# A change to a kernel

A Trainium2 kernel in Tile for eight cores. Each change is traced through the code before it is run; then its result is given, and at the end why.

## The inputs

From the reference program:

~~~python
kernel_name = 'mk_vit_tower_d1_tok_img512_r4_93eed6'
~~~

The reference program's inputs, by name, type and shape, before any split over the cores:

~~~text
x: bfloat16 [16, 3, 96, 96]
L0_tok_w: bfloat16 [128, 768]
L0_tok_b: bfloat16 [128]
L0_attn_w_q_u: bfloat16 [128, 512]
L0_attn_w_k_u: bfloat16 [128, 512]
L0_attn_w_v_u: bfloat16 [128, 512]
L0_attn_w_q_c: bfloat16 [128, 512]
L0_attn_w_k_c: bfloat16 [128, 512]
L0_attn_w_v_c: bfloat16 [128, 512]
L0_attn_w_out: bfloat16 [512, 128]
L0_ffn_Wg: bfloat16 [128, 8]
L0_ffn_W1: bfloat16 [8, 128, 512]
L0_ffn_b1: bfloat16 [8, 512]
L0_ffn_W2: bfloat16 [8, 512, 128]
L0_ffn_b2: bfloat16 [8, 128]
~~~

## The kernel

This version passes the check below.

~~~python
import concourse.bass as bass
from concourse import mybir
BF = mybir.dt.bfloat16
F32 = mybir.dt.float32
U32 = mybir.dt.uint32
ACT = mybir.ActivationFunctionType
ALU = mybir.AluOpType
AX = mybir.AxisListType
NEG = -1.0e30
EPS = 1e-5
EPS_HI = 0.0179443359375
EPS_LO = -5.5789947509765625e-05
def input_shard_spec():
    return {"x": (("core_a", "core_b", "hbm"), None, None, None)}
def kernel(tc, ins, outs):
    nc = tc.nc
    with (
        tc.sbuf_pool(name="sb", bufs=1) as sb,
        tc.psum_pool(name="ps", bufs=1) as ps,
        tc.manual_schedule(),
    ):
        _body(tc, nc, ins, outs, sb, ps)
def _body(tc, nc, ins, outs, sb, ps):
    x = ins["x"]
    out = outs[0]
    PE, DVE, AC, PL, SP = nc.tensor, nc.vector, nc.scalar, nc.gpsimd, nc.sync
    def f2(t):
        return t.rearrange("p a b -> p (a b)")
    def S(name, shape, dt=BF):
        return sb.tile(shape, dt, name=name)
    def P(name, shape, bank, dt=F32):
        return ps.tile(shape, dt, name=name, offset=bank * 2048)
    def mm(o, l, r, start, stop):
        PE.matmul(o, l, r, start=start, stop=stop, skip_group_check=True)
    w_sb = S("w_sb", [128, 784])
    x_sb = S("x_sb", [64, 12, 96])
    SP.dma_start(out=w_sb[:, 0:768], in_=ins["L0_tok_w"][:, :])
    xv = x[:, :, :, :].rearrange("b c (hp ph) w -> c b ph hp w", ph=16)
    ones1 = S("ones1", [128, 128])
    DVE.memset(ones1[:], 1.0)
    DVE.memset(x_sb[32:64].rearrange("p a b -> p (a b)").bitcast(U32), 0x3F803F80)
    def load_x(e, c, b):
        e.dma_start(out=x_sb[16 * c:16 * c + 16, 6 * b:6 * b + 6, :], in_=xv[c, b])
    load_x(AC, 0, 0)
    load_x(SP, 1, 0)
    load_x(AC, 2, 0)
    load_x(SP, 1, 1)
    load_x(AC, 2, 1)
    AC.preload_act_table_set("natural_log_exp_and_others")
    wts = {}
    for nme in ["k_u", "q_u", "v_u", "q_c", "k_c", "v_c"]:
        wts[nme] = S("w" + nme, [128, 512])
        SP.dma_start(out=wts[nme][:], in_=ins["L0_attn_w_" + nme][:, :])
    wo = S("wo", [128, 4, 128])
    SP.dma_start(out=wo[:], in_=ins["L0_attn_w_out"][:, :].rearrange("(c p) e -> p c e", p=128))
    w1 = S("w1", [128, 8, 512])
    w2 = S("w2", [128, 32, 128])
    w1v = ins["L0_ffn_W1"][:, :, :].rearrange("e d f -> d e f")
    w2v = ins["L0_ffn_W2"][:, :, :].rearrange("e (fb f) d -> f (e fb) d", f=128)
    for hlf in range(2):
        SP.dma_start(out=w1[:, 4 * hlf:4 * hlf + 4, :], in_=w1v[:, 4 * hlf:4 * hlf + 4, :])
    for hlf in range(2):
        SP.dma_start(out=w2[:, 16 * hlf:16 * hlf + 16, :], in_=w2v[:, 16 * hlf:16 * hlf + 16, :])
    ident = S("ident", [128, 128])
    cmat = S("cmat", [128, 129])
    onesm = S("onesm", [128, 128])
    zero1 = S("zero1", [128, 1])
    maskc = S("maskc", [128, 4, 36])
    masks = S("masks", [128, 4, 36])
    maska = S("maska", [128, 36])
    maskr = S("maskr", [128, 36])
    a_bd = S("a_bd", [128, 8, 128])
    p_bd = S("p_bd", [128, 8, 72])
    vT = S("vT", [128, 4, 2, 64])
    sq = S("sq", [128, 2, 64])
    b1t = S("b1t", [128, 128])
    b2t = S("b2t", [128, 128])
    two72 = S("two72", [128, 72])
    sel = S("sel", [128, 32, 144])
    epst = S("epst", [128, 1], F32)
    wg = S("wg", [128, 8])
    mhalf = S("mhalf", [72, 1], F32)
    PL.memset(mhalf[:], -0.5)
    DVE.memset(zero1[:], 0.0)
    DVE.memset(w_sb[:, 768:784], 0.0)
    DVE.memset(cmat[:, 128:129], 1.0 / 128)
    DVE.memset(epst[:], EPS)
    DVE.memset(onesm[:], 1.0 / 128)
    DVE.memset(sq[:], 0.0)
    PL.affine_select(
        out=ident[:], in_=ones1[:], pattern=[[-1, 128]], compare_op=ALU.is_equal,
        fill=0.0, base=0, channel_multiplier=1,
    )
    PL.dma_start(out=w_sb[:, 768:769], in_=ins["L0_tok_b"][:].unsqueeze(1))
    load_x(PL, 0, 1)
    DVE.tensor_scalar(cmat[:, 0:128], ident[:], 1.0 / 128, None, ALU.subtract)
    mrs = S("mrs", [128, 72])
    epsr = S("epsr", [128, 1])
    DVE.memset(mrs[:], 0.0)
    DVE.memset(epsr[:], 0.0)
    DVE.memset(epsr[0:1], EPS_HI)
    DVE.memset(epsr[32:33], EPS_LO)
    DVE.memset(a_bd[:], 0.0)
    DVE.memset(p_bd[:], 0.0)
    DVE.memset(vT[:], 0.0)
    for im in range(2):
        sl = slice(64 * im, 64 * im + 64)
        PL.affine_select(
            out=masks[sl], in_=zero1[sl].unsqueeze(1).broadcast_to([64, 4, 36]),
            pattern=[[0, 4], [-1, 36]], compare_op=ALU.is_gt, fill=NEG, base=0, channel_multiplier=1,
        )
    for im in range(2):
        sl = slice(64 * im, 64 * im + 64)
        PL.affine_select(
            out=maska[sl], in_=ones1[sl, 0:36], pattern=[[1, 36]], compare_op=ALU.is_ge,
            fill=0.0, base=0, channel_multiplier=-1,
        )
    for im in range(2):
        sl = slice(64 * im, 64 * im + 64)
        PL.affine_select(
            out=maskc[sl], in_=zero1[sl].unsqueeze(1).broadcast_to([64, 4, 36]),
            pattern=[[0, 4], [-1, 36]], compare_op=ALU.is_ge, fill=NEG, base=0, channel_multiplier=1,
        )
    PL.memset(b1t[:], 0.0)
    PL.memset(b2t[:], 0.0)
    PL.memset(two72[:], 2.0)
    PL.dma_start(out=wg[:], in_=ins["L0_ffn_Wg"][:, :])
    PL.dma_start(out=b1t[0:32, :], in_=ins["L0_ffn_b1"][:, :].rearrange("e (fb f) -> (e fb) f", f=128))
    PL.dma_start(out=b2t[0:8, :], in_=ins["L0_ffn_b2"][:, :])
    ndum = [0]
    def warm(n, bank):
        dm = P(f"dm{ndum[0]}", [128, 128], bank)
        ndum[0] += 1
        for _ in range(n):
            mm(dm[:], ones1[:], ones1[:], True, True)
    warm(20, 7)
    wT = S("wT", [64, 16, 129])
    wview = w_sb[:, :].rearrange("e (m q) -> e q m", q=16)
    qord = list(range(2, 16)) + [0, 1]
    g0 = 0
    for g, gn in enumerate([3, 3, 3, 3, 2, 2]):
        qs = qord[g0:g0 + gn]
        g0 += gn
        pw = P(f"pwT{g}", [64, 3, 129], g)
        for j, q in enumerate(qs):
            mm(pw[0:49, j, :], wview[:, q], cmat[:], True, True)
        dst = wT[0:49, qs[0]:qs[0] + len(qs), :]
        if g % 2 == 0:
            DVE.tensor_copy(dst, pw[0:49, 0:len(qs)])
        else:
            AC.copy(dst, pw[0:49, 0:len(qs)])
    xq = x_sb[:, :, :].rearrange("p bh (wp q) -> p q (bh wp)", q=16)
    hT = P("hT", [128, 72], 6)
    for i, q in enumerate(qord):
        mm(hT[:], wT[0:49, q, 0:128], xq[0:49, q], i == 0, i == 15)
    hc = S("hc", [128, 72])
    sqv = sq[:, :, 0:36]
    AC.activation(sqv, hT[:].rearrange("p (a b) -> p a b", a=2), ACT.Square)
    DVE.tensor_copy(hc[:], hT[:])
    hlo = S("hlo", [128, 72])
    DVE.tensor_tensor(hlo[:], hT[:], hc[:], ALU.subtract)
    warm(7, 7)
    pj = {}
    def proj(nme, bank):
        pt = P("p" + nme, [128, 4, 72], bank)
        for blk in range(4):
            mm(pt[:, blk, :], wts[nme][:, 128 * blk:128 * blk + 128], hc[:], True, True)
        pj[nme] = pt
    varp = P("varp", [128, 73], 4)
    mm(varp[:, 0:72], onesm[:], sqv, True, True)
    mm(varp[:, 72:73], sq[:].rearrange("p a b -> p (a b)"), onesm[:, 0:1], True, True)
    proj("k_u", 0)
    proj("q_u", 2)
    proj("v_u", 1)
    proj("q_c", 5)
    proj("k_c", 6)
    lnv = S("lnv", [128, 73], F32)
    rst = S("rst", [128, 73], F32)
    AC.activation(lnv[:], varp[:], ACT.Ln, bias=epst[:])
    AC.activation(rst[:], lnv[:], ACT.Exp, scale=-0.5)
    rcol = rst[:, 72:73]
    qk = {n: S("s" + n, [128, 4, 72]) for n in ["k_u", "q_u", "v_u", "q_c", "k_c"]}
    rb = rst[:, 0:72].unsqueeze(1).broadcast_to([128, 4, 72])
    DVE.tensor_scalar(qk["k_u"][:], pj["k_u"][:], 1.0 / 16, None, ALU.mult)
    DVE.tensor_tensor(qk["q_u"][:], pj["q_u"][:], rb, ALU.mult)
    AC.copy(qk["v_u"][:], pj["v_u"][:])
    AC.preload_act_table_set("exp_and_others")
    PL.tensor_scalar(maskr[:], maska[:], rcol, None, ALU.mult)
    wos = S("wos", [128, 4], F32)
    womn = S("womn", [128, 4])
    wt64 = S("wt64", [128, 4, 64], F32)
    wt32 = S("wt32", [128, 4, 32], F32)
    PL.tensor_tensor(wt64[:], wo[:, :, 0:64], wo[:, :, 64:128], ALU.add)
    PL.tensor_tensor(wt32[:], wt64[:, :, 0:32], wt64[:, :, 32:64], ALU.add)
    PL.tensor_copy(sel[:], ident[:, 0:32].unsqueeze(2).broadcast_to([128, 32, 144]))
    DVE.tensor_tensor(qk["q_c"][:], pj["q_c"][:], rb, ALU.mult)
    DVE.tensor_tensor(qk["k_c"][:], pj["k_c"][:], rb, ALU.mult)
    wgc = S("wgc", [128, 8])
    wgp = P("wgp", [128, 8], 3)
    mm(wgp[:], cmat[:, 0:128], wg[:], True, True)
    DVE.tensor_copy(wgc[:], wgp[:])
    def scores(p, hp, lname, rname, start):
        for hh in range(4):
            for im in range(2):
                mm(
                    p[64 * im:64 * im + 36, 36 * hh:36 * hh + 36],
                    qk[lname][64 * hp:64 * hp + 64, hh, 36 * im:36 * im + 36],
                    qk[rname][64 * hp:64 * hp + 64, hh, 36 * im:36 * im + 36],
                    start, True,
                )
    sg = P("sg", [128, 2, 512], 0)
    for hp in range(2):
        mm(sg[:, hp, 0:144], ident[:], f2(masks[:]), True, False)
    for hp in range(2):
        scores(sg[:, hp, :], hp, "k_u", "q_u", False)
    aps = []
    for hp, bank in ((0, 2), (1, 4)):
        a = P(f"ap{hp}", [128, 144], bank)
        scores(a, hp, "v_u", "q_c", True)
        aps.append(a)
    th = S("th", [128, 2, 4, 36])
    for hp in range(2):
        AC.activation(f2(th[:, hp]), sg[:, hp, 0:144], ACT.Tanh, scale=rcol)
    for hp in range(2):
        for im in range(2):
            sl = slice(64 * im, 64 * im + 36)
            DVE.tensor_tensor(
                a_bd[sl, 4 * hp:4 * hp + 4, 64 * im:64 * im + 36],
                aps[hp][sl].rearrange("p (b c) -> p b c", b=4),
                maskr[sl].unsqueeze(1).broadcast_to([36, 4, 36]),
                ALU.mult,
            )
    wog = S("wog", [128, 4, 9])
    DVE.tensor_reduce(wos[:], wt32[:], AX.X, ALU.add)
    DVE.tensor_scalar(womn[:], wos[:], -1.0 / 128, None, ALU.mult)
    DVE.tensor_scalar(wog[:, :, 8], wos[:], 1.0 / 128, None, ALU.mult)
    scp = []
    def causal(hp, bank):
        p = P(f"sc{hp}", [128, 144], bank)
        scp.append(p)
        mm(p[:], ident[:], f2(maskc[:]), True, False)
        scores(p, hp, "q_c", "k_c", False)
    causal(0, 6)
    wotp = P("wotp", [128, 4, 128], 7)
    for hh in range(4):
        mm(wotp[:, hh, :], wo[:, hh, :], ident[:], True, True)
    proj("v_c", 3)
    sus = []
    for hp, bank in ((0, 5), (1, 4)):
        su = P(f"su{hp}", [128, 4, 36], bank)
        for hh in range(4):
            mm(su[:, hh, :], a_bd[:, 4 * hp + hh, :], ones1[:, 0:36], True, False)
            mm(su[:, hh, :], a_bd[:, 4 * hp + hh, :], th[:, hp, hh, :], False, True)
        sus.append(su)
    causal(1, 2)
    t2 = S("t2", [128, 2, 144], F32)
    for hp in range(2):
        AC.activation(t2[:, hp], f2(sus[hp][:]), ACT.Tanh, scale=1.0 / 32)
    AC.copy(vT[:, :, :, 0:36], pj["v_c"][:].rearrange("p a (b c) -> p a b c", b=2))
    woT = S("woT", [128, 4, 128])
    AC.copy(woT[:], wotp[:])
    warm(4, 1)
    vw = S("vw", [128, 8, 128])
    vwps = []
    def vhead(hp, hh):
        return vT[64 * hp:64 * hp + 64, hh].rearrange("p a b -> p (a b)")
    def vout(hp):
        vwp = P(f"vwp{hp}", [128, 4, 128], hp)
        vwps.append(vwp)
        for hh in range(4):
            sl = slice(64 * hp, 64 * hp + 64)
            mm(vwp[:, hh, :], vhead(hp, hh), wo[sl, hh, :], True, False)
            mm(vwp[:, hh, :], vhead(hp, hh), womn[sl, hh:hh + 1].broadcast_to([64, 128]), False, True)
    vout(0)
    misc = P("misc", [128, 104], 4)
    for hh in range(4):
        mm(misc[:, 8 * hh:8 * hh + 8], woT[:, hh, :], wgc[:], True, True)
    for i, q in enumerate(qord):
        mm(misc[0:1, 32:104], wT[0:49, q, 128:129], xq[0:49, q], i == 0, i == 15)
    vout(1)
    AC.copy(wog[:, :, 0:8], misc[:, 0:32].rearrange("p (a b) -> p a b", b=8))
    vwg = S("vwg", [128, 8, 9])
    vgps = []
    for hp, bank in ((0, 6), (1, 5)):
        vgp = P(f"vgp{hp}", [128, 4, 9], bank)
        vgps.append(vgp)
        for hh in range(4):
            mm(vgp[:, hh, :], vhead(hp, hh), wog[64 * hp:64 * hp + 64, hh, :], True, True)
    u = S("u", [128, 2, 144], F32)
    z = S("z", [128, 2, 144], F32)
    m = S("m", [128, 2, 4], F32)
    d = S("d", [128, 2, 4, 36], F32)
    pe = S("pe", [128, 2, 4, 36])
    sm = S("sm", [128, 2, 4], F32)
    rs = S("rs", [128, 2, 4], F32)
    pn = S("pn", [128, 2, 4, 36])
    zv = [z[:, hp].rearrange("p (h k) -> p h k", k=36) for hp in range(2)]
    for hp in range(2):
        DVE.scalar_tensor_tensor(u[:, hp], t2[:, hp], 1.0, f2(sus[hp][:]), ALU.add, ALU.mult)
    for hp in range(2):
        DVE.scalar_tensor_tensor(z[:, hp], u[:, hp], -0.25, scp[hp][:], ALU.mult, ALU.add)
    for hp in range(2):
        DVE.tensor_reduce(m[:, hp], zv[hp], AX.X, ALU.max)
    for hp in range(2):
        DVE.tensor_tensor(d[:, hp], zv[hp], m[:, hp].unsqueeze(2).broadcast_to([128, 4, 36]), ALU.subtract)
        AC.activation(pe[:, hp], d[:, hp], ACT.Exp, scale=0.125)
    AC.copy(mrs[0:1], misc[0:1, 32:104])
    for hp in range(2):
        AC.activation(vw[:, 4 * hp:4 * hp + 4], vwps[hp][:], ACT.Copy, scale=rcol)
    for hp in range(2):
        DVE.tensor_reduce(sm[:, hp], pe[:, hp], AX.X, ALU.add)
    for hp in range(2):
        DVE.reciprocal(rs[:, hp], sm[:, hp])
    for hp in range(2):
        DVE.tensor_tensor(pn[:, hp], pe[:, hp], rs[:, hp].unsqueeze(2).broadcast_to([128, 4, 36]), ALU.mult)
    for hp in range(2):
        DVE.tensor_scalar(vwg[:, 4 * hp:4 * hp + 4], vgps[hp][:], rcol, None, ALU.mult)
    warm(14, 7)
    for hp in range(2):
        h4 = slice(4 * hp, 4 * hp + 4)
        ptps = [P(f"ptp{hp}{im}", [128, 4, 36], ((4, 3), (2, 6))[hp][im]) for im in range(2)]
        for im in range(2):
            for hh in range(4):
                mm(ptps[im][64 * im:64 * im + 36, hh, :], pn[:, hp, hh, :],
                   ident[:, 64 * im:64 * im + 36], True, True)
        DVE.tensor_copy(p_bd[0:36, h4, 0:36], ptps[0][0:36])
        AC.copy(p_bd[64:100, h4, 36:72], ptps[1][64:100])
    acc = P("acc", [72, 129], 7)
    mm(acc[:, 128:129], two72[:], epsr[:], True, True)
    mm(acc[:, 0:128], hc[:], ident[:], True, False)
    mm(acc[:, 0:128], hlo[:], ident[:], False, False)
    for h in range(8):
        mm(acc[:, 0:128], p_bd[:, h, :], vw[:, h, :], False, h == 7)
    lg = P("lg", [72, 8], 0)
    mm(lg[:], hc[:], wgc[:], True, False)
    for h in range(8):
        mm(lg[:], p_bd[:, h, :], vwg[:, h, 0:8], False, h == 7)
    groups = [(1, 1, 3), (2, 2, 3), (4, 2, 3), (6, 1, 3), (1, 1, 3), (2, 2, 3), (4, 1, 3), (5, 1, 2)]
    b0s = [sum(nb * per for _, nb, per in groups[:i]) for i in range(len(groups))]
    fps = {}
    def bias(gi):
        bank, nb, per = groups[gi]
        fps[gi] = P(f"f{gi}", [128, nb, 512], bank)
        for k in range(nb):
            s0 = b0s[gi] + k * per
            mm(fps[gi][:, k, 0:144 * per], b1t[:], f2(sel[:, s0:s0 + per, :]), True, False)
    ss = S("ss", [72, 1], F32)
    sq2 = S("sq2", [72, 129])
    rs2 = S("rs2", [72, 1], F32)
    h2s = S("h2s", [72, 128])
    mx8 = S("mx8", [72, 8], F32)
    df = S("df", [72, 1], F32)
    tr = S("tr", [72, 1], F32)
    ih = S("ih", [72, 72])
    irs = S("irs", [72, 72])
    dg = S("dg", [72, 72])
    h2n = S("h2n", [72, 128])
    xT = S("xT", [128, 2, 72])
    AC.activation(sq2[:], acc[:], ACT.Square, scale=128 ** -0.5, accum_out=ss[:])
    PL.tensor_tensor(rs2[:], ss[:], mhalf[:], ALU.pow)
    for gi in range(4):
        bias(gi)
    DVE.max(mx8[:], lg[:])
    DVE.tensor_scalar(df[:], mx8[:, 0:1], mx8[:, 1:2], 0.5, ALU.subtract, ALU.mult)
    DVE.tensor_copy(h2s[:], acc[:, 0:128])
    DVE.tensor_scalar(h2n[:], h2s[:], -1.0, None, ALU.mult)
    AC.activation(tr[:], df[:], ACT.Tanh, scale=rs2[:])
    AC.preload_act_table_set("gelu_and_others")
    DVE.tensor_scalar(ih[:], ident[0:72, 0:72], rs2[:], 0.5, ALU.mult, ALU.mult)
    DVE.tensor_scalar(irs[:], ident[0:72, 0:72], rs2[:], None, ALU.mult)
    DVE.scalar_tensor_tensor(dg[:], ih[:], tr[:], ih[:], ALU.mult, ALU.add)
    xTp = P("xTp", [128, 2, 72], 0)
    mm(xTp[:, 1], h2s[:], irs[:], True, False)
    mm(xTp[:, 1], h2n[:], dg[:], False, True)
    mm(xTp[:, 0], h2s[:], dg[:], True, True)
    DVE.tensor_copy(xT[:], xTp[:])
    def ffn1(gi):
        bank, nb, per = groups[gi]
        for j in range(nb * per):
            blk = b0s[gi] + j
            mm(fps[gi][:, j // per, 144 * (j % per):144 * (j % per) + 144],
               w1[:, blk // 4, 128 * (blk % 4):128 * (blk % 4) + 128], f2(xT[:]), False, True)
    gs = {}
    gs = {}
    def gelu(gi):
        bank, nb, per = groups[gi]
        n = nb * per
        g = S(f"g{gi}", [128, n, 144])
        AC.activation(g[:].rearrange("p (a b) c -> p a (b c)", a=nb), fps[gi][:, :, 0:144 * per], ACT.Gelu)
        if gi == 7:
            gs[gi] = g
            return
        gs[gi] = S(f"gs{gi}", [128, n, 72])
        DVE.tensor_tensor(gs[gi][:], g[:, :, 0:72], g[:, :, 72:144], ALU.add)
    accT = P("accT", [128, 72], 0)
    def ffn2(gi):
        bank, nb, per = groups[gi]
        n = nb * per
        for j in range(n):
            blk = b0s[gi] + j
            if gi < 6:
                mm(accT[:], w2[:, blk, :], gs[gi][:, j, :], blk == 0, blk == b0s[6] - 1)
            elif gi < 7:
                mm(acc[:, 0:128], gs[gi][:, j, :], w2[:, blk, :], False, False)
            else:
                for i in range(2):
                    mm(acc[:, 0:128], gs[gi][:, j, 72 * i:72 * i + 72], w2[:, blk, :], False, blk == 31 and i == 1)
    def up(gi):
        if gi > 3:
            bias(gi)
        ffn1(gi)
    for gi in range(4):
        up(gi)
        gelu(gi)
    for h in range(8):
        mm(acc[:, 0:128], p_bd[:, h, :], vwg[:, h, 8:9].broadcast_to([128, 128]), False, False)
    mm(acc[:, 0:128], mrs[:], ones1[:], False, False)
    mm(acc[:, 0:128], two72[:], b2t[:], False, False)
    ffn2(0)
    up(4)
    gelu(4)
    up(5)
    gelu(5)
    ffn2(1)
    up(6)
    ffn2(2)
    up(7)
    ffn2(3)
    ffn2(4)
    ffn2(5)
    accS = S("accS", [128, 72])
    DVE.tensor_copy(accS[:], accT[:])
    gelu(6)
    gelu(7)
    mm(acc[:, 0:128], accS[:], ident[:], False, False)
    ffn2(6)
    ffn2(7)
    ob = S("ob", [72, 128])
    DVE.tensor_copy(ob[:], acc[:, 0:128])
    every = S("every", [36, 8, 256])
    with tc.collective(replica_groups=[list(range(8))], shared_outs=[every[:]], sems=1) as cc:
        (recv,) = cc.sems
        inc = cc.remote_dma_broadcast_einops(
            every[:], ob[:], remote_sem=recv, repeat="R (q two) f -> S q R (two f)", sizes={"two": 2}
        )
        cc.wait_inc(recv, inc, acquire=[every[:]])
    SP.dma_start(out=out[:, :, :].flatten().rearrange("(r q f) -> q r f", r=8, q=36), in_=every[:])
~~~

## The check

Each version is built for the chip and then run in the instruction-level simulator with its race detector on. The run must end, and the outputs must be finite and agree with the reference within bounds. A version can fail by a data race, a semaphore race, a deadlock, NaN or inf, wrong values, a read of memory that it has not written, or a refusal by the build. The simulator fills memory that was never written with NaN and refuses most reads of bytes that still belong to an earlier tile. Tile gives a tile its slot at its first write; tiles of one tag take their slots in the order in which the code first writes them, while other ready work may be reordered; a deadlock over slots is found when the kernel is built.

## Change 1, to the kernel above

~~~diff
--- before.py
+++ after.py
@@ -272,13 +272,14 @@
             mm(vwp[:, hh, :], vhead(hp, hh), wo[sl, hh, :], True, False)
             mm(vwp[:, hh, :], vhead(hp, hh), womn[sl, hh:hh + 1].broadcast_to([64, 128]), False, True)
     vout(0)
-    misc = P("misc", [128, 104], 4)
+    wgq = P("wgq", [128, 4, 8], 4)
     for hh in range(4):
-        mm(misc[:, 8 * hh:8 * hh + 8], woT[:, hh, :], wgc[:], True, True)
+        mm(wgq[:, hh, :], woT[:, hh, :], wgc[:], True, True)
+    vout(1)
+    mrp = P("mrp", [1, 72], 3)
     for i, q in enumerate(qord):
-        mm(misc[0:1, 32:104], wT[0:49, q, 128:129], xq[0:49, q], i == 0, i == 15)
-    vout(1)
-    AC.copy(wog[:, :, 0:8], misc[:, 0:32].rearrange("p (a b) -> p a b", b=8))
+        mm(mrp[:], wT[0:49, q, 128:129], xq[0:49, q], i == 0, i == 15)
+    AC.activation(vw[:, 0:4], vwps[0][:], ACT.Copy, scale=rcol)
     vwg = S("vwg", [128, 8, 9])
     vgps = []
     for hp, bank in ((0, 6), (1, 5)):
@@ -304,9 +305,10 @@
     for hp in range(2):
         DVE.tensor_tensor(d[:, hp], zv[hp], m[:, hp].unsqueeze(2).broadcast_to([128, 4, 36]), ALU.subtract)
         AC.activation(pe[:, hp], d[:, hp], ACT.Exp, scale=0.125)
-    AC.copy(mrs[0:1], misc[0:1, 32:104])
-    for hp in range(2):
-        AC.activation(vw[:, 4 * hp:4 * hp + 4], vwps[hp][:], ACT.Copy, scale=rcol)
+    DVE.tensor_copy(wog[:, :, 0:8], wgq[:])
+    AC.preload_act_table_set("gelu_and_others")
+    AC.activation(vw[:, 4:8], vwps[1][:], ACT.Copy, scale=rcol)
+    AC.copy(mrs[0:1], mrp[:])
     for hp in range(2):
         DVE.tensor_reduce(sm[:, hp], pe[:, hp], AX.X, ALU.add)
     for hp in range(2):
@@ -315,7 +317,7 @@
         DVE.tensor_tensor(pn[:, hp], pe[:, hp], rs[:, hp].unsqueeze(2).broadcast_to([128, 4, 36]), ALU.mult)
     for hp in range(2):
         DVE.tensor_scalar(vwg[:, 4 * hp:4 * hp + 4], vgps[hp][:], rcol, None, ALU.mult)
-    warm(14, 7)
+    warm(9, 7)
     for hp in range(2):
         h4 = slice(4 * hp, 4 * hp + 4)
         ptps = [P(f"ptp{hp}{im}", [128, 4, 36], ((4, 3), (2, 6))[hp][im]) for im in range(2)]
@@ -365,9 +367,8 @@
     DVE.tensor_copy(h2s[:], acc[:, 0:128])
     DVE.tensor_scalar(h2n[:], h2s[:], -1.0, None, ALU.mult)
     AC.activation(tr[:], df[:], ACT.Tanh, scale=rs2[:])
-    AC.preload_act_table_set("gelu_and_others")
     DVE.tensor_scalar(ih[:], ident[0:72, 0:72], rs2[:], 0.5, ALU.mult, ALU.mult)
-    DVE.tensor_scalar(irs[:], ident[0:72, 0:72], rs2[:], None, ALU.mult)
+    PL.tensor_scalar(irs[:], ident[0:72, 0:72], rs2[:], None, ALU.mult)
     DVE.scalar_tensor_tensor(dg[:], ih[:], tr[:], ih[:], ALU.mult, ALU.add)
     xTp = P("xTp", [128, 2, 72], 0)
     mm(xTp[:, 1], h2s[:], irs[:], True, False)
~~~

### Trace

1. The diff, hunk by hunk.
   - Hunk 1: `misc` (bank 4, [128,104]) is split into `wgq` ([128,4,8], bank 4) and `mrp` ([1,72], bank 3). `vout(1)` now comes between them. `AC.copy(wog[:, :, 0:8], misc...)` is removed here, and an ACT write of `vw[:, 0:4]` from `vwps[0]` (bank 0) takes its place.
   - Hunk 2: after the `d`/`pe` loop, `DVE.tensor_copy(wog[:, :, 0:8], wgq[:])`, a gelu table preload, `vw[:, 4:8]` from `vwps[1]` (bank 1), and `AC.copy(mrs[0:1], mrp[:])`.
   - Hunk 3: `warm(14, 7)` becomes `warm(9, 7)`.
   - Hunk 4: the old gelu preload is removed and `irs` moves from DVE to PL.

2. `wgq` on bank 4. Its 4·8·4 = 128 bytes per partition replace the previous 416. The bank's earlier tile is `su1`, from `for hp, bank in ((0, 5), (1, 4))`. Its readers are the ACT Tanh into `t2` and `DVE.scalar_tensor_tensor(u[:, hp], t2[:, hp], 1.0, f2(sus[hp][:]), ...)`, which is printed later. Could the first `wgq` matmul wait for something that waits for it? `u[1]` needs `t2[1]`, `su1` and the DVE work before it (`womn`, `wog[:, :, 8]`). None of these needs a PE instruction from `wgq` onward, so PE waits and then proceeds. Each of the four matmuls uses `start=True` on its own 8 columns, and none accumulates further, so clearing the bank's bits does no harm.

3. `mrp` on bank 3. The earlier tile is `pv_c`, from `proj("v_c", 3)`, whose reader is the `AC.copy(vT[...], pj["v_c"]...)` ahead of `vout(0)`. Of PE's work, that copy waits only for what is already issued. The accumulation has 16 trips: i=0 is q=2 with start, i=8 is q=10 with neither flag, and i=15 is q=1 with stop. `wT[0:49, q, 128:129]` gives one output row, and `xq[0:49, q]` gives 72 columns, which matches [1,72]. No other group opens in bank 3 during these trips. The next owner is `ptp01`, which must follow `AC.copy(mrs[0:1], mrp[:])`. That copy is printed before it and depends only on the `mrp` chain and on earlier ACT work.

4. The moved `vw[:, 0:4]`. `vwps[0]` is written by `vout(0)`, and `rcol` is a column of `rst`, written much earlier by Exp. The shapes agree, [128,4,128] on both sides. `vw` has its first reader at `acc`, far below, and `vw[:, 4:8]` is filled before that. Both halves are closed.

5. The moved `wog` write: who writes `wog[:, :, 0:8]`, and is that before its first read? The writers in order:
   - `wog = S("wog", [128, 4, 9])`: a declaration with no memset anywhere.
   - `DVE.tensor_scalar(wog[:, :, 8], wos[:], 1.0 / 128, ...)`: column 8 only.
   - Formerly, `AC.copy(wog[:, :, 0:8], misc...)` stood just before `vwg = S(...)`. Hunk 1 deletes it.
   - Now, `DVE.tensor_copy(wog[:, :, 0:8], wgq[:])` stands after the `d`/`pe` loop.

   The reader is `mm(vgp[:, hh, :], vhead(hp, hh), wog[64 * hp:64 * hp + 64, hh, :], True, True)`. It lies in the `for hp, bank in ((0, 6), (1, 5))` loop, unchanged context at the end of hunk 1. It is thus printed before `u`, `z`, `m`, `d` and the new copy.

6. The loop by hand. At hp=0, hh=0, the moving operand is `wog[0:64, 0, 0:9]`: element 8 is written and elements 0 to 7 are not. At hp=0, hh=3, it is `wog[0:64, 3, 0:9]`, with the same split. At hp=1, hh=3, it is `wog[64:128, 3, 0:9]`, again the same. All eight matmuls read eight unwritten bf16 columns out of nine.

7. Could the schedule put the DVE copy first? Dependencies follow the order in which instructions are traced. A read traced before a write gives a write-after-read edge, so the copy waits for the `vgp` matmuls rather than feeding them. PE work also stays in printed order under `tc.manual_schedule()`. So the copy comes after all eight reads on every schedule, and since the two are ordered this is not a race.

8. Does the new edge close a cycle? `vgp0` takes bank 6 from `sc0`, so it waits for DVE `z[0]`. `vgp1` takes bank 5 from `su0`, so it waits for `u[0]`. Both stand ahead of the `wog` copy on DVE. The copy then waits for PE to finish `vgp`. All the waits run forward, so the program does not hang.

9. The result of the read. `wog` has its own name and slot in a `bufs=1` pool, so no earlier tile's bytes lie there, and the memory is never-written fill, NaN. It would travel through `vgp[..., 0:8]` into `vwg[:, :, 0:8]` by the DVE multiply with `rcol`, then into `lg`, `mx8`, `df`, `tr`, `dg` and `xT`, and so into the output. The unwritten read itself comes before any of these values.

10. Remaining places.
    - `DVE.tensor_copy(wog..., wgq[:])` takes one PSUM input, which is legal.
    - `PL.tensor_scalar(irs...)` has `ident`, `rs2` and `irs` all in SBUF, which respects the Trainium skill's rule (PSUM page) that GpSimd cannot touch PSUM. `rs2` is produced on PL too. The skill warns that Pool order does not order the Q7 cores against each other, but Tile makes this read of `rs2` wait for its write.
    - The gelu preload now precedes only Copy, Square and Tanh before Gelu. Both Exp activations on `d` come before it. Whether Tanh is in that set is not listed; the ScalarE page says the back end puts a load before every activation that needs one, so at worst this costs time.
    - `warm(9, 7)` only shortens a dummy run that later tiles do not read.

11. Weighing. One fault stands, and it holds on every schedule: the `vgp` matmuls read `wog[:, :, 0:8]` before any instruction writes it. It would be met at the first `vgp0` matmul. NaN in `lg` and in the output is its consequence and might be what a tool names, but the cause and the first event are the read of unwritten memory. Races, deadlock and build refusal found no support in the printed lines. The forecast is a failure by reading memory never written.

Verdict before the run: it reads memory that it has not written, or goes out of bounds (chance of passing: 3 in 100).

### Result

The version read memory that it had not written, or went out of bounds.

~~~text
concourse.bass_interp.WorkerFailure: Worker process crashed during simulation: 1 (exit code 1), 2 (exit code 1), 3 (exit code 1), 4 (exit code 1), 5 (exit code 1), 6 (exit code 1), 7 (exit code 1), 8 (exit code 1)
Worker 1 raised RuntimeError: Attempt to read data for sbuf tensor wog_372 (id: 55) accessed memory that's partially uninitialized
(The other workers' errors are in this exception's `raised`, and on stderr.)
~~~

## Trying a fix

Steps 5 to 7 found it: `wog_372` (id 55) is `wog`, partially uninitialized because only column 8 of 9 precedes the `vgp` reads. The loop must follow the DVE copy; raising the copy above `u` would deadlock, since `wgq` waits for `u[1]` to free bank 4.

~~~diff
--- before.py
+++ after.py
@@ -283,9 +283,4 @@
     vwg = S("vwg", [128, 8, 9])
     vgps = []
-    for hp, bank in ((0, 6), (1, 5)):
-        vgp = P(f"vgp{hp}", [128, 4, 9], bank)
-        vgps.append(vgp)
-        for hh in range(4):
-            mm(vgp[:, hh, :], vhead(hp, hh), wog[64 * hp:64 * hp + 64, hh, :], True, True)
     u = S("u", [128, 2, 144], F32)
     z = S("z", [128, 2, 144], F32)
@@ -307,4 +302,9 @@
         AC.activation(pe[:, hp], d[:, hp], ACT.Exp, scale=0.125)
     DVE.tensor_copy(wog[:, :, 0:8], wgq[:])
+    for hp, bank in ((0, 6), (1, 5)):
+        vgp = P(f"vgp{hp}", [128, 4, 9], bank)
+        vgps.append(vgp)
+        for hh in range(4):
+            mm(vgp[:, hh, :], vhead(hp, hh), wog[64 * hp:64 * hp + 64, hh, :], True, True)
     AC.preload_act_table_set("gelu_and_others")
     AC.activation(vw[:, 4:8], vwps[1][:], ACT.Copy, scale=rcol)
~~~

All nine columns of `wog` are now written before the eight `vgp` matmuls. No PE work was printed between the old and new places, so PE order stays. The copy waits for `wgq`, which needs only the earlier `u[1]`; `vgp` waits for the copy, and `vwg` follows, so no cycle forms. Banks 5 and 6 are free after `u[0]` and `z[0]`. The remaining risk is a hidden fault, chiefly Tanh after the gelu preload. Chance of passing: 91 in 100.

The patched version passed the check.

The pass confirms that nine written columns reach the `vgp` matmuls and that the new order does not hang; the patched version was not run on a chip. The patch cures the fault and keeps the DVE copy. The forecast's "needs only the earlier `u[1]`" is false: `wgq` also needs `woT` and `wgc`. The other hunks were not tested alone.

## Why change 1 failed

Two rules decide the case: by the stated check a version can fail by a read of memory that it has not written, and by Tile's dependencies, which follow the order in which instructions are traced (step 7), a reader printed before a writer in straight code is not fed by it. Before the change, `AC.copy(wog[:, :, 0:8], misc...)` stood ahead of the `vgp` loop and protected it.

A chip would be harmed (not run): the matmuls would take whatever bytes SBUF held, and these reach `vwg[:, h, 0:8]`, then `lg` and the expert weighting.

The trace in hindsight. The verdict before the run was right, and for the right cause. Step 5 decided it, by listing every writer of `wog` against the place of the `vgp` loop, and step 6 holds in its counts. Step 7 rests partly on how the builder orders a read traced before a write; the result agrees with it. Step 3 says that `AC.copy(mrs[0:1], mrp[:])` depends only on the `mrp` chain and on earlier ACT work; that is false, since it also follows `DVE.memset(mrs[:], 0.0)`. That memset is printed far above and needs nothing from `mrp` onward, so the step's conclusion stands. Step 10 leaves the set holding Tanh open. The patched version keeps that early gelu preload, so the check accepts it, while its cost stays unmeasured. Step 8's finding of no hang in the failing version is borne out by its build, since a deadlock over slots is found when the kernel is built; the simulated run stopped at the read, and the patched version had `vgp` in another place.

To carry over. When a change moves the copy that fills part of a tile to a later place or another engine, list every writer of that tile and check, for each reader, that every part it reads is still written by a line that stands before it.
